# A change to a kernel

A Trainium2 kernel in Tile for eight cores. Each change is traced through the code before it is run; then its result is given, and at the end why.

## The inputs

From the reference program:

~~~python
kernel_name = 'mk_seq_postln_d2_jaxref_r8_3cc907'
~~~

The reference program's inputs, by name, type and shape, before any split over the cores:

~~~text
L0_attn_x: bfloat16 [4, 512, 128]
L0_attn_w_qkv: bfloat16 [128, 384]
L0_attn_wo: bfloat16 [128, 128]
L0_attn_lambda_q1: bfloat16 [8]
L0_attn_lambda_q2: bfloat16 [8]
L0_attn_lambda_k1: bfloat16 [8]
L0_attn_lambda_k2: bfloat16 [8]
L0_attn_norm_w: bfloat16 [16, 8]
L0_ffn_w_gate: bfloat16 [352, 128]
L0_ffn_w_up: bfloat16 [352, 128]
L0_ffn_w_down: bfloat16 [128, 352]
L1_attn_Wq: bfloat16 [128, 1024]
L1_attn_bq: bfloat16 [1024]
L1_attn_Wk: bfloat16 [128, 256]
L1_attn_bk: bfloat16 [256]
L1_attn_Wv: bfloat16 [128, 256]
L1_attn_bv: bfloat16 [256]
L1_attn_Wo: bfloat16 [1024, 128]
L1_attn_bo: bfloat16 [128]
L1_ffn_Wr: bfloat16 [128, 8]
L1_ffn_br: bfloat16 [8]
L1_ffn_ln_g: bfloat16 [128]
L1_ffn_ln_b: bfloat16 [128]
L1_ffn_W1: bfloat16 [8, 128, 512]
L1_ffn_b1: bfloat16 [8, 512]
L1_ffn_W2: bfloat16 [8, 512, 128]
L1_ffn_b2: bfloat16 [8, 128]
~~~

## The kernel

This version passes the check below. Parts that the changes do not touch are left out, as marked.

~~~python
import contextlib
import functools
import numpy as np
import ml_dtypes
import concourse.tile as tile
from concourse import bass, mybir
from concourse.libnrt import (
    TRN2_NUM_CORES_PER_NODE,
    PhysicalAddress,
    get_dma_mask_from_physical,
    logical_to_physical_core_id,
)
from concourse.kernels.custom_comms.operand import DstId, remote_transfer
F32 = mybir.dt.float32
F16 = mybir.dt.float16
BF = mybir.dt.bfloat16
I32 = mybir.dt.int32
AF = mybir.ActivationFunctionType
OP = mybir.AluOpType
AX = mybir.AxisListType
PS = bass.MemoryType.PSUM
NODE = TRN2_NUM_CORES_PER_NODE
def input_shard_spec():
    return {"L0_attn_x": (("core_a", "core_b"), None, None)}
@functools.cache
def routes(node_id_4):
    phys = [logical_to_physical_core_id(lg, node_id_4, trn_type="TRN2") for lg in range(NODE)]
    out = {}
    for lg, ps in enumerate(phys):
        first = lg - lg % 8
        row = []
        for r in range(8):
            pd = phys[first + r]
            m = get_dma_mask_from_physical(ps, pd)
            row.append((pd, [e for e in range(16) if m >> e & 1]))
        out[ps] = (lg % 8, row)
    return out
def consts():
# ... lines 39 to 46 left out
    csk = np.stack([cs[:, p.reshape(-1)] for p in pos])
    mask = np.stack([np.where(p[0].reshape(-1)[:, None] <= p[0, 0].reshape(-1)[None, :], 0.0, -1e30)
                     for p in pos]).astype(ml_dtypes.bfloat16)
    rr = np.arange(128) % 32
    mq = -((rr >= 8) & (rr < 12)).astype(np.float32)
    mk = -((rr >= 4) & (rr < 8)).astype(np.float32)
    w8 = np.tile(np.arange(8, 0, -1, dtype=np.float32), (128, 2))
    misc = np.concatenate([mq[:, None], mk[:, None], w8, (2.0 ** 14 * (rr == 12).astype(np.float32))[:, None]], 1)
    dup = np.tile(np.eye(64, dtype=np.float16), (2, 2))
    return eye, csk, mask, misc, dup
def kernel(tc: tile.TileContext, ins: dict, outs: list) -> None:
    nc = tc.nc
    ins = {k: v[tuple(slice(None) for _ in v.shape)] for k, v in ins.items()}
# ... lines 60 to 68 left out
    V, A, T, G, S = nc.vector, nc.scalar, nc.tensor, nc.gpsimd, nc.sync
    pid = nc.sync.partition_id()
    hf = pid % 2
    ET = mybir.EngineType
    with contextlib.ExitStack() as ctx:
        cp = ctx.enter_context(tc.sbuf_pool(name="cp", bufs=1))
        held = {}
        def sb(shape, dt, name):
            if name not in held:
                held[name] = cp.tile(shape, dt, name=name)
            return held[name]
        x_sb = sb([128, 4, 128], BF, "x_sb")
        A.dma_start(out=x_sb[:], in_=ins["L0_attn_x"][0].rearrange("(c p) e -> p c e", p=128))
        wq0 = sb([128, 3, 64], BF, "wq0")
        S.dma_start(out=wq0[:], in_=ins["L0_attn_w_qkv"].rearrange("p (s h k) -> p h s k", s=3, h=2)[:, bass.ds(hf, 1)].rearrange("p h s k -> p (h s) k"))
        eyeb = sb([128, 128], BF, "eyeb")
        A.dma_start(out=eyeb[:], in_=d_eyeb[:, :])
        msc = sb([128, 19], F32, "msc")
        S.dma_start(out=msc[:], in_=d_misc[:, :])
        dz = sb([128, 512], BF, "dz")
        V.memset(dz[:], 0.0)
        ones = sb([128, 256], BF, "ones")
# ... lines 91 to 98 left out
        A.activation(out=warm[:, 0:1], in_=warm[:, 1:2], func=AF.Exp)
        wg_raw = sb([88, 2, 4, 128], BF, "wg_raw")
        S.dma_start(out=wg_raw[:, 0], in_=ins["L0_ffn_w_gate"].rearrange("(c p) k -> p c k", p=88))
# ... lines 102 to 104 left out
        S.dma_start(out=wg_raw[:, 1], in_=ins["L0_ffn_w_up"].rearrange("(c p) k -> p c k", p=88))
        eyef = sb([128, 128], F32, "eyef")
        S.dma_start(out=eyef[:], in_=d_eye[:, :])
        wd_raw = sb([128, 352], BF, "wd_raw")
        S.dma_start(out=wd_raw[:], in_=ins["L0_ffn_w_down"][:, :])
        nw = sb([128, 64], BF, "nw")
        S.dma_start(out=nw[:], in_=ins["L0_attn_norm_w"].rearrange("(h a) d -> h a d", h=2)[bass.ds(hf, 1)].rearrange("h a d -> h (a d)").to_broadcast([128, 64]))
        wo0b = sb([128, 128], BF, "wo0b")
        S.dma_start(out=wo0b[:], in_=ins["L0_attn_wo"][:, :])
# ... lines 114 to 118 left out
        csk = sb([128, 4, 2, 64], F32, "csk")
        S.dma_start(out=csk[:].rearrange("p c w f -> p (c w f)"), in_=d_csk[bass.ds(hf, 1)].rearrange("h p f -> (h p) f"))
        msk = sb([128, 64], BF, "msk")
        S.dma_start(out=msk[:], in_=d_mask[bass.ds(hf, 1)].rearrange("h p f -> (h p) f"))
        eyeh = sb([128, 128], F16, "eyeh")
        S.dma_start(out=eyeh[:], in_=d_eyeh[:, :])
        duph = sb([128, 128], F16, "duph")
        S.dma_start(out=duph[:], in_=d_dup[:, :])
        wq1 = sb([128, 1024], BF, "wq1")
        S.dma_start(out=wq1[:], in_=ins["L1_attn_Wq"][:, :])
        wk1 = sb([128, 256], BF, "wk1")
        S.dma_start(out=wk1[:], in_=ins["L1_attn_Wk"][:, :])
        wv1 = sb([128, 256], BF, "wv1")
        S.dma_start(out=wv1[:], in_=ins["L1_attn_Wv"][:, :])
        wo1 = sb([128, 8, 128], BF, "wo1")
        S.dma_start(out=wo1[:], in_=ins["L1_attn_Wo"].rearrange("(c p) e -> p c e", p=128))
        brow = sb([128, 2816], BF, "brow")
        G.memset(brow[:], 0.0)
        bqk = brow[0:1, 0:2560].rearrange("p (h s d) -> p h s d", h=20, s=2)
        for h0, n, nm in ((0, 16, "L1_attn_bq"), (16, 4, "L1_attn_bk")):
            src = ins[nm].rearrange("(o h d) -> o h d", o=1, h=n)
            S.dma_start(out=bqk[:, h0:h0 + n, 0, :], in_=src)
            S.dma_start(out=bqk[:, h0:h0 + n, 1, 0:32], in_=src[:, :, 32:64])
            S.dma_start(out=bqk[:, h0:h0 + n, 1, 32:64], in_=src[:, :, 0:32])
        S.dma_start(out=brow[0:1, 2560:2816], in_=ins["L1_attn_bv"].unsqueeze(0))
        bob = sb([128, 128], BF, "bob")
        S.dma_start(out=bob[:], in_=ins["L1_attn_bo"].unsqueeze(0).to_broadcast([128, 128]))
        wrb = sb([128, 8], BF, "wrb")
        S.dma_start(out=wrb[:], in_=ins["L1_ffn_Wr"][:, :])
        brb = sb([128, 8], BF, "brb")
        S.dma_start(out=brb[:], in_=ins["L1_ffn_br"].unsqueeze(0).to_broadcast([128, 8]))
        gbr = sb([128, 2], BF, "gbr")
        S.dma_start(out=gbr[:, 0:1], in_=ins["L1_ffn_ln_g"].unsqueeze(1))
        S.dma_start(out=gbr[:, 1:2], in_=ins["L1_ffn_ln_b"].unsqueeze(1))
        b1r = sb([32, 128], BF, "b1r")
        S.dma_start(out=b1r[:], in_=ins["L1_ffn_b1"].rearrange("e (c f) -> (e c) f", f=128))
        b2r = sb([8, 128], BF, "b2r")
        S.dma_start(out=b2r[:], in_=ins["L1_ffn_b2"][:, :])
        w1 = sb([128, 8, 512], BF, "w1")
        S.dma_start(out=w1[:], in_=ins["L1_ffn_W1"].rearrange("e d f -> d e f"))
        w2 = sb([128, 8, 4, 128], BF, "w2")
        S.dma_start(out=w2[:], in_=ins["L1_ffn_W2"].rearrange("e (c f) d -> f e c d", f=128))
        wq2 = sb([128, 16, 2, 64], BF, "wq2")
        wqv = wq1[:].rearrange("p (h d) -> p h d", h=16)
        G.tensor_copy(out=wq2[:, :, 0, :], in_=wqv)
        G.tensor_copy(out=wq2[:, :, 1, 0:32], in_=wqv[:, :, 32:64])
        G.tensor_copy(out=wq2[:, :, 1, 32:64], in_=wqv[:, :, 0:32])
        wk2 = sb([128, 4, 2, 64], BF, "wk2")
        wkv = wk1[:].rearrange("p (h d) -> p h d", h=4)
        G.tensor_copy(out=wk2[:, :, 0, :], in_=wkv)
        G.tensor_copy(out=wk2[:, :, 1, 0:32], in_=wkv[:, :, 32:64])
        G.tensor_copy(out=wk2[:, :, 1, 32:64], in_=wkv[:, :, 0:32])
        gb = sb([128, 2], F32, "gb")
        G.tensor_copy(out=gb[:], in_=gbr[:])
        wrf = sb([128, 8], F32, "wrf")
        G.tensor_copy(out=wrf[:], in_=wrb[:])
        stg = nc.dram_tensor("stg", (2, 4, 2, 128, 128), BF)[:, :, :, :, :]
        for i in range(4):
            S.dma_start(out=stg[i // 2, 2 * (i % 2):2 * (i % 2) + 2].rearrange("c j p e -> (c j p e)").rearrange("(p f) -> p f", p=128), in_=dz[:])
        MG = 1.5 * 2.0 ** 22
        def quant(src, dst, nb, name, weight, E=None):
            E = E or V
            p = src.shape[0]
            am = cp.tile([p, nb], F32, name=name + "am")
            rr = cp.tile([p, nb], F32, name=name + "rr")
            ee = cp.tile([p, nb, 16], F32, name=name + "ee")
# ... lines 185 to 204 left out
        MA = (1.0 + 2.0 ** -10) * 2.0 ** 22
        def aquant(src, dst, nb, name):
            p = src.shape[0]
            am = sb([p, nb], F32, name + "am")
            rr = sb([p, nb], F32, name + "rr")
# ... lines 210 to 228 left out
        def run(g):
            for _ in g:
                pass
# ... lines 232 to 235 left out
        def ln_steps(make, z, os, name, twice=None):
            st = sb([128, 6], F32, name + "st")
            mv = sb([128, 2], F32, name + "mv")
            rs = sb([128, 2], F32, name + "rs")
            nr = 1 if twice is None else 2
            make(z)
            yield
            V.bn_stats(out=st[:], in_=z)
            yield
            V.bn_aggr(out=mv[:], in_=st[:])
            A.activation(out=rs[:, 0:1], in_=mv[:, 1:2], func=AF.Sqrt, bias=eps[:, 0:1], scale=1.0)
            if nr == 2:
                A.activation(out=rs[:, 1:2], in_=mv[:, 1:2], func=AF.Sqrt, bias=eps[:, 2:3], scale=1.0 + 1e-5)
            yield
            V.reciprocal(out=rs[:, 0:nr], in_=rs[:, 0:nr])
            yield
            if nr == 2:
                V.tensor_scalar(out=twice, in0=z, scalar1=mv[:, 0:1], scalar2=rs[:, 1:2], op0=OP.subtract, op1=OP.mult)
            for o in os:
                V.tensor_scalar(out=o, in0=z, scalar1=mv[:, 0:1], scalar2=rs[:, 0:1], op0=OP.subtract, op1=OP.mult)
            yield
        def unsafe(rd, n, name):
            a = sb([128, n], BF, name + "a")
            b = sb([128, n], BF, name + "b")
            f = sb([1, 1], F32, name + "f")
            fi = sb([1, 1], I32, name + "i")
            G.tensor_scalar(out=a[:], in0=rd, scalar1=1e18, scalar2=None, op0=OP.is_le)
            G.tensor_scalar(out=b[:], in0=rd, scalar1=1e-30, scalar2=None, op0=OP.is_ge)
            G.tensor_tensor(out=a[:], in0=a[:], in1=b[:], op=OP.mult)
            yield
            t = mtile()
            T.matmul(t[0:1, 0:n], lhsT=ones[:, 0:1], rhs=a[:], start=True, stop=True)
            yield
            V.tensor_reduce(out=f[:], in_=t[0:1, 0:n], axis=AX.X, op=OP.add)
            G.tensor_scalar(out=fi[:], in0=f[:], scalar1=-1.0, scalar2=128.0 * n, op0=OP.mult, op1=OP.add)
            yield
            return nc.values_load(fi[0:1, 0:1], min_val=0, max_val=128 * n)
        def finish(g):
            while True:
                try:
                    next(g)
                except StopIteration as e:
                    return e.value
# ... lines 279 to 282 left out
        on = sb([128, 8, 8, 4], F32, "on")
        ss = sb([128, 8, 4], F32, "ss")
        lt = sb([128, 2, 8], F32, "lt")
        ls = sb([128, 2], F32, "ls")
        lam = sb([128, 1], F32, "lam")
        nwf = sb([128, 8, 8], F32, "nwf")
        rd0 = sb([128, 4, 4, 4], F32, "rd0")
        rd1 = sb([128, 2, 16], F32, "rd1")
        wo0 = sb([128, 128], F32, "wo0")
        wgf = sb([88, 2, 32, 16], F32, "wgf")
        wdf = sb([128, 22, 16], F32, "wdf")
# ... lines 294 to 297 left out
        x2 = sb([128, 2, 128], F32, "x2")
# ... lines 299 to 302 left out
        ppool = pst.enter_context(tc.sbuf_pool(name="pp", bufs=4))
        ORD = {ET.PE, ET.Activation, ET.DVE}
        def stile(shape=(128, 2, 512), dt=F32):
            return pa.tile(list(shape), dt, name="s")
        def mtile(shape=(128, 512), dt=F32):
            return pm.tile(list(shape), dt, name="m")
        def dummies(n):
            d = stile()
            for i in range(n):
                T.matmul(d[:, i % 2, :], lhsT=dz[:, 0:128], rhs=dz[:], start=True, stop=True)
        def prime(f, after=None):
            A.activation(out=warm[:, 0:1], in_=warm[:, 1:2] if after is None else after, func=f)
        with tc.manual_schedule(engines=ORD):
            dmy = pa.tile([128, 2, 512], F32, name="s")
            for i in range(6):
                T.matmul(dmy[:, i % 2, :], lhsT=dz[:, 0:128], rhs=dz[:], start=True, stop=True)
            xtp = pm.tile([128, 4, 128], BF, name="m")
# ... lines 320 to 330 left out
            def qk_mm(t, s, ps):
                T.matmul(ps, lhsT=wst[:, s, t].rearrange("p a b -> p (a b)"), rhs=xT[:], start=True, stop=True)
            def qk_stack(t, s, ps, lo=0, hi=512):
                V.scalar_tensor_tensor(out=qk[:, s, t, lo:hi], in0=qk[:, s, t, lo:hi], scalar=msc[:, s:s + 1], in1=ps[:, lo:hi], op0=OP.mult, op1=OP.add)
            pq0 = pa.tile([128, 2, 512], F32, name="s")
            pk0 = pm.tile([128, 512], F32, name="m")
# ... lines 337 to 342 left out
            pv0 = pm.tile([128, 512], F32, name="m")
# ... lines 344 to 350 left out
            def lam_a():
                V.tensor_tensor(out=lt[:], in0=lamv[:, 0::2, :], in1=lamv[:, 1::2, :], op=OP.mult)
                V.tensor_reduce(out=ls[:], in_=lt[:], axis=AX.X, op=OP.add)
            def lam_work():
                V.scalar_tensor_tensor(out=lam[:], in0=ls[:, 1:2], scalar=-0.8, in1=ls[:, 0:1], op0=OP.add, op1=OP.subtract)
                V.tensor_scalar(out=nwf[:].rearrange("p h d -> p (h d)"), in0=nw[:], scalar1=0.2, scalar2=None, op0=OP.mult)
                V.tensor_copy(out=wo0[:], in_=wo0b[:])
            def qk_work(t, s):
                ps = pm.tile([128, 512], F32, name="m")
                qk_mm(t, s, ps[:])
                V.tensor_copy(out=qk[:, s, t, :], in_=ps[:])
                qk_stack(t, s, ps[:])
            def fin1(src):
                tp = pm.tile([128, 4, 4, 32], F32, name="m")
                for c in range(4):
                    T.transpose(tp[:, c].rearrange("p a b -> p (a b)"), src[:, 128 * c:128 * c + 128], eyef[:])
                return tp
            def fin2(t, tp, rd, sso, onwo, nwi):
                V.reciprocal(out=rd, in_=tp[:, :, :, 8])
                yield
# ... lines 371 to 383 left out
            def fin(t):
                h2 = slice(2 * t, 2 * t + 2)
                return fin2(t, fin1(osb[:, t]), rd0[:, t], ss[:, h2], onw[:, :, h2], nwf[:, h2])
            def w_tr(s):
                wt = pa.tile([128, 2, 512], F32, name="s")[:, 0, :]
                for c in range(4):
                    T.transpose(wt[:, 88 * c:88 * c + 88], wgf[:, s].rearrange("p (c b) k -> p c (b k)", c=4)[:, c, :], eyef[:88, :88])
                A.copy(out=wguT[:, s, :], in_=wt[:, 0:352])
            def wd_tr():
                wt = pa.tile([128, 2, 512], F32, name="s")[:, 0, :]
                wdv = wdf[:].rearrange("p b k -> p (b k)")
                for c in range(3):
                    kk = 128 if c < 2 else 96
                    T.transpose(wt[:kk, 128 * c:128 * c + 128], wdv[:, 128 * c:128 * c + kk], eyef[:])
                A.copy(out=wdT[:, 0:2, :], in_=wt[:, 0:256].rearrange("p (c f) -> p c f", c=2))
                A.copy(out=wdT[:96, 2, :], in_=wt[:96, 256:384])
# ... lines 400 to 403 left out
            def weave(*gs):
                gs = [iter(g) for g in gs]
                while gs:
                    for g in list(gs):
                        if next(g, StopIteration) is StopIteration:
                            gs.remove(g)
            def take(g, k):
                for _ in range(k):
                    yield next(g, None)
# ... lines 413 to 430 left out
            def s_mm(kc, qk_, rows=12):
                r = []
                for jj in range(2):
                    sp = pa.tile([128, 2, 512], F32, name="s")
                    for j2 in range(2):
                        j = 2 * jj + j2
                        T.matmul(sp[:, j2, :], lhsT=qk_[32 * j:32 * j + rows, 1, 128 * kc:128 * kc + 128], rhs=qk_[32 * j:32 * j + rows, 0, :],
                                 start=True, stop=True, tile_position=(32 * j, 0))
                    r.append(sp)
                return r
            def exps(cur):
                pts = []
                for jj in range(2):
                    pt = ppool.tile([128, 2, 512], F32, name="p")
                    A.activation(out=pt[:], in_=cur[jj][:], func=AF.Exp, scale=SC0)
                    pts.append(pt)
                return pts
            def pv_mm0(pv, kc, vs_, pts):
                for j in range(4):
                    T.matmul(pv[32 * j:32 * j + 32, :], lhsT=vs_[:, kc, j // 2, :], rhs=pts[j // 2][:, j % 2, :], start=(kc == 0), stop=(kc == 3),
                             tile_position=(0, 32 * j), skip_group_check=True)
            sps = s_mm(0, qk[:, :, 0])
            pv = None
            for k in range(16):
# ... lines 455 to 459 left out
                if kc == 0:
                    if t:
                        V.tensor_copy(out=osb[:, t - 1, :], in_=pv[:])
                    pv = pm.tile([128, 512], F32, name="m")
# ... lines 464 to 471 left out
            g3 = fin(3)
            next(g3)
            w_tr(0)
            w_tr(1)
            wd_tr()
            dummies(3)
            u0 = unsafe(rd0[:].rearrange("p t c j -> p (t c j)"), 64, "u0")
            next(u0)
            run(g3)
            z1 = sb([128, 2, 128], F32, "z1")
            def proj0(u=iter(()), warm_up=True):
                A.activation(out=ss[:], in_=ss[:], func=AF.Sqrt, bias=eps[:, 1:2], scale=0.125)
                V.reciprocal(out=ss[:], in_=ss[:])
                V.tensor_tensor(out=on[:], in0=onw[:], in1=ss[:].unsqueeze(1).to_broadcast([128, 8, 8, 4]), op=OP.mult)
                wop = stile()
                for j in range(2):
                    T.matmul(wop[:, j, 0:128], lhsT=on[:, 4 * j:4 * j + 4].rearrange("p d h c -> p (d h c)"), rhs=wo0[:], start=True, stop=True)
                next(u, None)
                if warm_up:
                    dummies(7)
                next(u, None)
                weave(*(ln_steps(lambda o, j=j: V.tensor_tensor(out=o, in0=wop[:, j, 0:128], in1=xo[:, j, :], op=OP.add), z1[:, j, :], [x1[:, j, :]], f"l1{j}") for j in range(2)))
            proj0(u0)
            flag0 = finish(u0)
        with tc.If(flag0 > 0, preferred_fallthrough_block=False):
            mm = sb([128, 2, 3, 128], F32, "hqT")[:].rearrange("p j c f -> p (j c f)")[:, 0:512].rearrange("p (c j r) -> p c j r", c=4, j=4)
            V.memset(mm, 0.0)
            qkl = sb([128, 16, 256], F16, "qs")[:, 0:4].rearrange("p (s h) q -> p s (h q)", s=2)
# ... lines 500 to 505 left out
            with tc.For_i(0, 4) as t:
# ... lines 507 to 524 left out
                run(fin2("l", fin1(osl), rdl[:], ssl[:], onl[:], nwl[:]))
                V.tensor_copy(out=ss[:, bass.ds(t * 2, 2), :], in_=ssl[:])
                V.tensor_copy(out=onw[:, :, bass.ds(t * 2, 2), :], in_=onl[:])
            proj0(warm_up=False)
        with tc.manual_schedule(engines=ORD):
            prime(AF.Silu, x1[:, 0, 0:1])
            dummies(8)
            x2T = sb([128, 256], F16, "x2T")
            xn2 = sb([128, 4, 2, 64], F16, "xn2")
            x2h = sb([128, 2, 128], F16, "x2h")
            x2p = sb([128, 256], F16, "x2p")
            xq = sb([128, 16, 16], F32, "xq")
            xqT = sb([128, 2, 128], F32, "xqT")
# ... lines 538 to 556 left out
            def hquant(j):
                V.tensor_tensor(out=hh_[:, j, :], in0=hh_[:, j, :], in1=gus[j][:, 1, 0:352], op=OP.mult)
                yield
                yield from aquant(hh_[:, j, :].rearrange("p (b k) -> p b k", k=16), hq[:, j, 0:22], 22, f"qh{j}")
            def down(j):
                ht = stile()
                hv = hq[:, j].rearrange("p b k -> p (b k)")
                for c in range(3):
                    T.transpose(ht[:, 0, 128 * c:128 * c + 128], hv[:, 128 * c:128 * c + 128], eyef[:])
                A.copy(out=hqT[:, j].rearrange("p c f -> p (c f)"), in_=ht[:, 0, 0:384])
                for c in range(3):
                    T.matmul(ht[:, 1, 0:128], lhsT=hqT[:, j, c, :], rhs=wdT[:, c, :], start=(c == 0), stop=(c == 2))
                return ht
            def ln2(j, ht):
                yield from ln_steps(lambda o: V.tensor_tensor(out=o, in0=ht[:, 1, 0:128], in1=x1[:, j, :], op=OP.add), z2[:, j, :], [x2h[:, j, :], x2[:, j, :]], f"l2{j}")
            h0, h1 = hquant(0), hquant(1)
            weave(take(h0, 5))
            weave(h0, take(h1, 5))
            d0 = down(0)
            run(h1)
# ... lines 577 to 587 left out
        with tc.collective(replica_groups=[list(range(8))], shared_outs=[x2p[:]], sems=1, stream="a", alternate_barrier_sems=True) as cc:
            for arm in tc.SwitchCoreId([mybir.EngineType.Pool], n=nsw):
# ... lines 590 to 593 left out
                cc.remote_dma_fused([remote_transfer(dst_ids=[DstId(rid=pa_.rid, pnc=pa_.pnc)], dma_engine_mask=sum(1 << e for e in eng),
                                                     remote_sem=cc.sems[0].sem, src=x2T[:], dst=x2p[:])])
            cc.wait_inc(cc.sems[0], 16, acquire=[x2p[:]])
        b1T = sb([128, 32], F32, "b1T")
        x2b = sb([128, 2, 128], F32, "x2b")
        G.tensor_tensor(out=x2b[:], in0=x2[:], in1=bob[:].unsqueeze(1).to_broadcast([128, 2, 128]), op=OP.add)
        qs = sb([128, 16, 256], F16, "qs")
        kc_ = sb([128, 4, 512], F16, "kc_")
        ks = sb([128, 4, 512], F16, "ks")
        v1 = sb([128, 4, 4, 65], F16, "v1")
        G.memset(v1[:], 1.0)
        P01 = sb([128, 16, 2, 256], BF, "P01")
        P23 = sb([128, 16, 2, 128], BF, "P23")
        G.memset(P01[:, :, 1, 0:64], 0.0)
        G.memset(P23[:, :, 1, 0:64], 0.0)
        z3 = sb([128, 2, 128], F32, "z3")
        x3 = sb([128, 2, 128], F32, "x3")
        ao = sb([128, 2, 16, 64], F16, "ao")
        aoT = sb([128, 4, 4, 128], F16, "aoT")
        xnb = sb([128, 2, 128], BF, "xnb")
        with tc.manual_schedule(engines=ORD):
            bp = mtile((128, 64), BF)
            T.transpose(bp[:, 32:64], b1r[:], eyeb[:32, :32])
            V.tensor_copy(out=b1T[:], in_=bp[:, 32:64])
            cskf = csk[:].rearrange("p c w f -> p (c w f)")
            def q_mm(kv):
                t = stile()
                for i in range(4):
                    h = 4 * kv + i
                    o = t[:, i // 2, 256 * (i % 2):256 * (i % 2) + 256]
                    T.matmul(o, lhsT=wq2[:, h].rearrange("p s d -> p (s d)"), rhs=x2T[:], start=True, stop=False)
                    T.matmul(o, lhsT=brow[:, 128 * h:128 * h + 128], rhs=ones[:], start=False, stop=True)
                return t
            def q_rope(kv, t):
                V.tensor_tensor(out=qs[:, 4 * kv:4 * kv + 4, :].rearrange("p h (c f) -> p h c f", c=4), in0=t[:].rearrange("p b (h c f) -> p (b h) c f", h=2, c=4),
                                in1=csk[:, :, 0, :].unsqueeze(1).to_broadcast([128, 4, 4, 64]), op=OP.mult)
            def k_mm(kv2, t, w):
                for i in range(2):
                    kv = 2 * kv2 + i
                    o = t[:, i, :].rearrange("p (c w f) -> p c w f", c=4, w=2)[:, :, w, :]
                    T.matmul(o, lhsT=wk2[:, kv].rearrange("p s d -> p (s d)"), rhs=(x2T if w == 0 else x2p)[:], start=(w == 0), stop=False, skip_group_check=True)
                    T.matmul(o, lhsT=brow[:, 2048 + 128 * kv:2176 + 128 * kv], rhs=ones[:], start=False, stop=True, skip_group_check=True)
            def k_rope(kv, t):
                V.tensor_tensor(out=kc_[:, kv, :], in0=t[:, kv % 2, :], in1=cskf, op=OP.mult)
            def k_dup(kv):
                d = mtile()
                T.matmul(d[:], lhsT=duph[:], rhs=kc_[:, kv, :], start=True, stop=True)
                A.copy(out=ks[:, kv, :], in_=d[:])
            def v_mm(c2):
                t = mtile((128, 2, 256))
                for i in range(2):
                    T.matmul(t[:, i, :], lhsT=xn2[:, 2 * c2 + i].rearrange("p w f -> p (w f)"), rhs=wv1[:], start=True, stop=False)
                    T.matmul(t[:, i, :], lhsT=ones[:, 0:128], rhs=brow[:, 2560:2816], start=False, stop=True)
                return t
            def v_ev(c2, t):
                A.copy(out=v1[:, 2 * c2:2 * c2 + 2, :, 0:64], in_=t[:].rearrange("p c (h d) -> p c h d", h=4))
            def s_part(o, kv, h0, nh, c, ng=None):
                qs_, ks_ = (qs, ks) if ng is None else (qsl, ksl)
                nq = 256 - 64 * c
                o2 = o[:, 0:nh * nq].rearrange("p (h q) -> p h q", h=nh)
                T.matmul(o2[:, :, 0:64], lhsT=eyeb[:], rhs=msk[:].unsqueeze(1).to_broadcast([128, nh, 64]), start=True, stop=False, skip_group_check=True)
                T.matmul(o2, lhsT=ks_[:, kv, 128 * c:128 * c + 128], rhs=qs_[:, h0:h0 + nh, 64 * c:256], start=False, stop=ng is None, skip_group_check=True)
                if ng is not None:
                    T.matmul(o2, lhsT=onef[:], rhs=ng[:, h0:h0 + nh, 64 * c:256], start=False, stop=True, skip_group_check=True)
            def s_exp(kv, c, ng=None):
                h0 = 4 * kv
                t = stile()
                if c < 2:
                    nq = 256 - 64 * c
                    for b in range(2):
                        s_part(t[:, b, :], kv, h0 + 2 * b, 2, c, ng)
                    A.activation(out=P01[:, h0:h0 + 4, c, 64 * c:256].rearrange("p (b h) q -> p b h q", b=2),
                                 in_=t[:, :, 0:2 * nq].rearrange("p b (h q) -> p b h q", h=2), func=AF.Exp, scale=0.125)
                else:
                    for b in range(2):
                        s_part(t[:, b, :], kv, h0, 4, 2 + b, ng)
                    for b in range(2):
                        nq = 128 - 64 * b
                        A.activation(out=P23[:, h0:h0 + 4, b, 64 * b:128], in_=t[:, b, 0:4 * nq].rearrange("p (h q) -> p h q", h=4), func=AF.Exp, scale=0.125)
            def pv_mm(kv, j, v1=v1):
                o = mtile((128, 4, 65))
                for i in range(4):
                    h = 4 * kv + i
                    nck = 2 if j == 0 else 4
                    for c in range(nck):
                        lp = P01[:, h, c, 128 * j:128 * j + 128] if c < 2 else P23[:, h, c - 2, :]
                        T.matmul(o[:, i, :], lhsT=lp, rhs=v1[:, c, kv, :], start=(c == 0), stop=(c == nck - 1))
                return o
            def pv_norm(kv, j, o, rd1=rd1):
                rr = rd1[:, j, 4 * kv:4 * kv + 4]
                V.reciprocal(out=rr, in_=o[:, :, 64])
                V.tensor_tensor(out=ao[:, j, 4 * kv:4 * kv + 4, :], in0=o[:, :, 0:64], in1=rr.unsqueeze(2).to_broadcast([128, 4, 64]), op=OP.mult)
            def a_tr(kv):
                t = mtile((128, 4, 128), F16)
                for j in range(2):
                    for i in range(2):
                        T.transpose(t[:, 2 * j + i, :], ao[:, j, 4 * kv + 2 * i:4 * kv + 2 * i + 2, :].rearrange("p h d -> p (h d)"), eyeh[:])
                return t
            def a_ev(kv, t):
                V.tensor_copy(out=aoT[:, kv], in_=t[:])
            def wo_mm(wop, kv):
                for i in range(2):
                    for j in range(2):
                        T.matmul(wop[:, j, 0:128], lhsT=aoT[:, kv, 2 * j + i, :], rhs=wo1[:, 2 * kv + i, :], start=(kv == 0 and i == 0), stop=(kv == 3 and i == 1))
            def ln3(wop):
                weave(*(ln_steps(lambda o, j=j: V.tensor_tensor(out=o, in0=wop[:, j, 0:128], in1=x2b[:, j, :], op=OP.add), z3[:, j, :], [x3[:, j, :]], f"l3{j}", xnb[:, j, :]) for j in range(2)))
            tq = q_mm(0)
            ka, kb = stile(), stile()
            k_mm(0, ka, 0)
            k_mm(1, kb, 0)
# ... lines 704 to 715 left out
            k_rope(2, kb)
            k_rope(3, kb)
            s_exp(0, 1)
            nxt = None
            for kv in range(4):
                if kv < 3:
                    k_dup(kv + 1)
                    tq = q_mm(kv + 1)
                    q_rope(kv + 1, tq)
                s_exp(kv, 2)
                if kv < 3:
                    s_exp(kv + 1, 0)
                o0 = pv_mm(kv, 0)
                pv_norm(kv, 0, o0)
                if kv < 3:
                    s_exp(kv + 1, 1)
                o1 = pv_mm(kv, 1)
                pv_norm(kv, 1, o1)
                if kv == 3:
                    u1 = unsafe(rd1[:].rearrange("p j h -> p (j h)"), 32, "u1")
                    next(u1)
                    wop = stile()
                    for k2 in range(3):
                        wo_mm(wop, k2)
                ta = a_tr(kv)
                a_ev(kv, ta)
            prime(AF.Sqrt)
            wo_mm(wop, 3)
            next(u1)
            dummies(6)
            next(u1)
            ln3(wop)
            flag1 = finish(u1)
        with tc.If(flag1 > 0, preferred_fallthrough_block=False):
            qsl = qk[:, 0, 0:2].rearrange("p b (h q) -> p (b h) q", h=2)
            ksl = qk[:, 1, 0:1]
            v1l = sb([128, 4, 1, 65], F16, "v1l")
            rdm = sb([128, 2, 4], F32, "rdm")
            onef = sb([4, 128], F32, "onef")
            V.memset(onef[:], 1.0)
            m1 = sb([64, 4, 4], F32, "m1")
            n1 = osb[0:4, 2, 0:256]
            ng = osb[0:4, 0:2].rearrange("p b (h q) -> p (b h) q", h=2)
            with tc.For_i(0, 4) as kv:
                V.tensor_copy(out=qsl, in_=qs[:, bass.ds(kv * 4, 4), :])
                V.tensor_copy(out=ksl, in_=ks[:, bass.ds(kv, 1), :])
                V.tensor_copy(out=v1l[:], in_=v1[:, :, bass.ds(kv, 1), :])
                for h in range(4):
# ... lines 764 to 772 left out
                V.tensor_scalar(out=n1, in0=mt[0:4, 0:256], scalar1=-1.0, scalar2=None, op0=OP.mult)
                V.tensor_tensor(out=ng, in0=n1.unsqueeze(1).to_broadcast([4, 4, 256]), in1=eyef[0:4, 0:4].unsqueeze(2).to_broadcast([4, 4, 256]), op=OP.mult)
                for c in range(3):
                    s_exp(0, c, ng)
                for j in range(2):
                    pv_norm(0, j, pv_mm(0, j, v1l), rdm)
                V.tensor_copy(out=aoT[:, bass.ds(kv, 1)].rearrange("p o a b -> p (o a) b"), in_=a_tr(0)[:])
            wop = stile()
            for kv in range(4):
                wo_mm(wop, kv)
            ln3(wop)
        pst.close()
        z4 = sb([128, 2, 128], F32, "z4")
        xf = sb([128, 2, 128], BF, "xf")
        with tc.psum_pool(name="ph", bufs=5) as ph, tc.psum_pool(name="py", bufs=3) as py, tc.sbuf_pool(name="hp", bufs=3) as hp, \
                tc.manual_schedule(engines=ORD):
            def ytile(shape, dt=F32):
                return py.tile(list(shape), dt, name="y")
            def warmup(n):
                d = ph.tile([128, 512], F32, name="h")
                for i in range(n):
                    T.matmul(d[:], lhsT=dz[:, 0:128], rhs=dz[:], start=True, stop=True)
# ... lines 795 to 837 left out
            def late():
                otp = ytile([8, 2, 128], BF)
                for j in range(2):
                    T.transpose(otp[:, j, :], ohb[:, j, :], eyeb[:])
                A.copy(out=ohT[:], in_=otp[:])
                yield
                b2p = ytile([128, 2, 128])
                for j in range(2):
                    T.matmul(b2p[:, j, :], lhsT=ohT[:, j, :], rhs=b2r[:], start=True, stop=True)
                V.tensor_tensor(out=x3b[:], in0=b2p[:], in1=x3[:], op=OP.add)
                yield
            def hidden(e, side=iter(())):
                hs = hp.tile([128, 4, 256], BF, name="h")
                t = [ph.tile([128, 2, 256], F32, name="h") for _ in range(2)]
# ... lines 852 to 861 left out
            def second(e, hs):
                yp = ytile([128, 2, 128])
                for j in range(2):
                    for f in range(4):
                        T.matmul(yp[:, j, :], lhsT=hs[:, f, 128 * j:128 * j + 128], rhs=w2[:, e, f, :], start=(f == 0), stop=(f == 3))
                return yp
            def acc(e, yp):
                for j in range(2):
                    V.scalar_tensor_tensor(out=z4[:, j, :], in0=yp[:, j, :], scalar=oh[:, j, e:e + 1], in1=(z4 if e else x3b)[:, j, :], op0=OP.mult, op1=OP.add)
# ... lines 871 to 897 left out
~~~

## The check

Each version is built for the chip and then run in the instruction-level simulator with its race detector on. The run must end, and the outputs must be finite and agree with the reference within bounds. A version can fail by a data race, a semaphore race, a deadlock, NaN or inf, wrong values, a read of memory that it has not written, or a refusal by the build. The simulator fills memory that was never written with NaN and refuses most reads of bytes that still belong to an earlier tile. Tile gives a tile its slot at its first write; tiles of one tag take their slots in the order in which the code first writes them, while other ready work may be reordered; a deadlock over slots is found when the kernel is built.

## Change 1, to the kernel above

~~~diff
--- before.py
+++ after.py
@@ -132,15 +132,15 @@
         S.dma_start(out=wv1[:], in_=ins["L1_attn_Wv"][:, :])
         wo1 = sb([128, 8, 128], BF, "wo1")
         S.dma_start(out=wo1[:], in_=ins["L1_attn_Wo"].rearrange("(c p) e -> p c e", p=128))
-        brow = sb([128, 2816], BF, "brow")
-        G.memset(brow[:], 0.0)
-        bqk = brow[0:1, 0:2560].rearrange("p (h s d) -> p h s d", h=20, s=2)
-        for h0, n, nm in ((0, 16, "L1_attn_bq"), (16, 4, "L1_attn_bk")):
-            src = ins[nm].rearrange("(o h d) -> o h d", o=1, h=n)
-            S.dma_start(out=bqk[:, h0:h0 + n, 0, :], in_=src)
-            S.dma_start(out=bqk[:, h0:h0 + n, 1, 0:32], in_=src[:, :, 32:64])
-            S.dma_start(out=bqk[:, h0:h0 + n, 1, 32:64], in_=src[:, :, 0:32])
-        S.dma_start(out=brow[0:1, 2560:2816], in_=ins["L1_attn_bv"].unsqueeze(0))
+        brow = sb([24, 2, 64], BF, "brow")
+        for h0, n, nm in ((0, 16, "L1_attn_bq"), (16, 4, "L1_attn_bk"), (20, 4, "L1_attn_bv")):
+            src = ins[nm].rearrange("(h d) -> h d", h=n)
+            S.dma_start(out=brow[h0:h0 + n, 0, :], in_=src)
+            if h0 < 20:
+                S.dma_start(out=brow[h0:h0 + n, 1, 0:32], in_=src[:, 32:64])
+                S.dma_start(out=brow[h0:h0 + n, 1, 32:64], in_=src[:, 0:32])
+            else:
+                S.dma_start(out=brow[h0:h0 + n, 1, :], in_=src)
         bob = sb([128, 128], BF, "bob")
         S.dma_start(out=bob[:], in_=ins["L1_attn_bo"].unsqueeze(0).to_broadcast([128, 128]))
         wrb = sb([128, 8], BF, "wrb")
@@ -254,14 +254,20 @@
             for o in os:
                 V.tensor_scalar(out=o, in0=z, scalar1=mv[:, 0:1], scalar2=rs[:, 0:1], op0=OP.subtract, op1=OP.mult)
             yield
-        def unsafe(rd, n, name):
+        def unsafe(v, n, name, op, bound, low=None):
             a = sb([128, n], BF, name + "a")
             b = sb([128, n], BF, name + "b")
             f = sb([1, 1], F32, name + "f")
             fi = sb([1, 1], I32, name + "i")
-            G.tensor_scalar(out=a[:], in0=rd, scalar1=1e18, scalar2=None, op0=OP.is_le)
-            G.tensor_scalar(out=b[:], in0=rd, scalar1=1e-30, scalar2=None, op0=OP.is_ge)
-            G.tensor_tensor(out=a[:], in0=a[:], in1=b[:], op=OP.mult)
+            G.tensor_scalar(out=a[:], in0=v, scalar1=bound, scalar2=None, op0=op)
+            if low is None:
+                G.tensor_scalar(out=b[:], in0=v, scalar1=1e-30, scalar2=None, op0=OP.is_ge)
+                G.tensor_tensor(out=a[:], in0=a[:], in1=b[:], op=OP.mult)
+            else:
+                for w in (256, 128, 64, 32, 16, 8, 4):
+                    G.tensor_tensor(out=low[:, 0:w], in0=low[:, 0:w], in1=low[:, w:2 * w], op=OP.min)
+                G.tensor_scalar(out=b[0:1, 0:4], in0=low[:, 0:4], scalar1=1e-25, scalar2=None, op0=OP.is_ge)
+                G.tensor_tensor(out=a[0:1, 0:4], in0=a[0:1, 0:4], in1=b[0:1, 0:4], op=OP.mult)
             yield
             t = mtile()
             T.matmul(t[0:1, 0:n], lhsT=ones[:, 0:1], rhs=a[:], start=True, stop=True)
@@ -287,7 +293,6 @@
         lam = sb([128, 1], F32, "lam")
         nwf = sb([128, 8, 8], F32, "nwf")
         rd0 = sb([128, 4, 4, 4], F32, "rd0")
-        rd1 = sb([128, 2, 16], F32, "rd1")
         wo0 = sb([128, 128], F32, "wo0")
         wgf = sb([88, 2, 32, 16], F32, "wgf")
         wdf = sb([128, 22, 16], F32, "wdf")
@@ -475,7 +480,7 @@
             w_tr(1)
             wd_tr()
             dummies(3)
-            u0 = unsafe(rd0[:].rearrange("p t c j -> p (t c j)"), 64, "u0")
+            u0 = unsafe(rd0[:].rearrange("p t c j -> p (t c j)"), 64, "u0", OP.is_le, 1e18)
             next(u0)
             run(g3)
             z1 = sb([128, 2, 128], F32, "z1")
@@ -528,7 +533,17 @@
             proj0(warm_up=False)
         with tc.manual_schedule(engines=ORD):
             prime(AF.Silu, x1[:, 0, 0:1])
-            dummies(8)
+            b1T = sb([128, 32], F32, "b1T")
+            bcol = sb([128, 24], F32, "bcol")
+            bvb = sb([128, 4, 128], BF, "bvb")
+            bos = sb([128, 128], F32, "bos")
+            bp = mtile((128, 64), BF)
+            T.transpose(bp[:, 32:64], b1r[:], eyeb[:32, :32])
+            T.transpose(bp[:, 0:24], brow[:].rearrange("h s d -> h (s d)"), eyeb[:24, :24])
+            A.copy(out=b1T[:], in_=bp[:, 32:64])
+            A.copy(out=bcol[:], in_=bp[:, 0:24])
+            G.tensor_copy(out=bvb[:], in_=bcol[:, 20:24].unsqueeze(2).to_broadcast([128, 4, 128]))
+            dummies(9)
             x2T = sb([128, 256], F16, "x2T")
             xn2 = sb([128, 4, 2, 64], F16, "xn2")
             x2h = sb([128, 2, 128], F16, "x2h")
@@ -569,6 +584,11 @@
                 return ht
             def ln2(j, ht):
                 yield from ln_steps(lambda o: V.tensor_tensor(out=o, in0=ht[:, 1, 0:128], in1=x1[:, j, :], op=OP.add), z2[:, j, :], [x2h[:, j, :], x2[:, j, :]], f"l2{j}")
+            bop = mtile((128, 128))
+            for c in range(8):
+                T.matmul(bop[:], lhsT=bvb[:, c // 2, :], rhs=wo1[:, c, :], start=(c == 0), stop=(c == 7))
+            A.copy(out=bos[:], in_=bop[:])
+            G.tensor_tensor(out=bos[:], in0=bos[:], in1=bob[:], op=OP.add)
             h0, h1 = hquant(0), hquant(1)
             weave(take(h0, 5))
             weave(h0, take(h1, 5))
@@ -594,47 +614,41 @@
                 cc.remote_dma_fused([remote_transfer(dst_ids=[DstId(rid=pa_.rid, pnc=pa_.pnc)], dma_engine_mask=sum(1 << e for e in eng),
                                                      remote_sem=cc.sems[0].sem, src=x2T[:], dst=x2p[:])])
             cc.wait_inc(cc.sems[0], 16, acquire=[x2p[:]])
-        b1T = sb([128, 32], F32, "b1T")
         x2b = sb([128, 2, 128], F32, "x2b")
-        G.tensor_tensor(out=x2b[:], in0=x2[:], in1=bob[:].unsqueeze(1).to_broadcast([128, 2, 128]), op=OP.add)
+        G.tensor_tensor(out=x2b[:], in0=x2[:], in1=bos[:].unsqueeze(1).to_broadcast([128, 2, 128]), op=OP.add)
         qs = sb([128, 16, 256], F16, "qs")
         kc_ = sb([128, 4, 512], F16, "kc_")
         ks = sb([128, 4, 512], F16, "ks")
-        v1 = sb([128, 4, 4, 65], F16, "v1")
-        G.memset(v1[:], 1.0)
-        P01 = sb([128, 16, 2, 256], BF, "P01")
-        P23 = sb([128, 16, 2, 128], BF, "P23")
-        G.memset(P01[:, :, 1, 0:64], 0.0)
-        G.memset(P23[:, :, 1, 0:64], 0.0)
+        v1 = sb([128, 4, 4, 128], F16, "v1")
+        G.memset(v1[:, :, :, 64:128], 1.0)
+        P = sb([128, 4, 2560], BF, "P")
+        PO = (0, 1024, 1792, 2304)
         z3 = sb([128, 2, 128], F32, "z3")
         x3 = sb([128, 2, 128], F32, "x3")
-        ao = sb([128, 2, 16, 64], F16, "ao")
-        aoT = sb([128, 4, 4, 128], F16, "aoT")
+        aoT = sb([128, 4, 2, 256], F16, "aoT")
         xnb = sb([128, 2, 128], BF, "xnb")
+        acc = sb([128, 4, 3], F32, "acc")
+        low = sb([1, 4, 512], BF, "low")
         with tc.manual_schedule(engines=ORD):
-            bp = mtile((128, 64), BF)
-            T.transpose(bp[:, 32:64], b1r[:], eyeb[:32, :32])
-            V.tensor_copy(out=b1T[:], in_=bp[:, 32:64])
             cskf = csk[:].rearrange("p c w f -> p (c w f)")
             def q_mm(kv):
                 t = stile()
                 for i in range(4):
                     h = 4 * kv + i
-                    o = t[:, i // 2, 256 * (i % 2):256 * (i % 2) + 256]
-                    T.matmul(o, lhsT=wq2[:, h].rearrange("p s d -> p (s d)"), rhs=x2T[:], start=True, stop=False)
-                    T.matmul(o, lhsT=brow[:, 128 * h:128 * h + 128], rhs=ones[:], start=False, stop=True)
+                    T.matmul(t[:, i // 2, 256 * (i % 2):256 * (i % 2) + 256], lhsT=wq2[:, h].rearrange("p s d -> p (s d)"), rhs=x2T[:], start=True, stop=True)
                 return t
             def q_rope(kv, t):
-                V.tensor_tensor(out=qs[:, 4 * kv:4 * kv + 4, :].rearrange("p h (c f) -> p h c f", c=4), in0=t[:].rearrange("p b (h c f) -> p (b h) c f", h=2, c=4),
-                                in1=csk[:, :, 0, :].unsqueeze(1).to_broadcast([128, 4, 4, 64]), op=OP.mult)
+                for i in range(4):
+                    h = 4 * kv + i
+                    V.scalar_tensor_tensor(out=qs[:, h, :].rearrange("p (c f) -> p c f", c=4), in0=t[:, i // 2, 256 * (i % 2):256 * (i % 2) + 256].rearrange("p (c f) -> p c f", c=4),
+                                           scalar=bcol[:, h:h + 1], in1=csk[:, :, 0, :], op0=OP.add, op1=OP.mult)
             def k_mm(kv2, t, w):
                 for i in range(2):
                     kv = 2 * kv2 + i
                     o = t[:, i, :].rearrange("p (c w f) -> p c w f", c=4, w=2)[:, :, w, :]
-                    T.matmul(o, lhsT=wk2[:, kv].rearrange("p s d -> p (s d)"), rhs=(x2T if w == 0 else x2p)[:], start=(w == 0), stop=False, skip_group_check=True)
-                    T.matmul(o, lhsT=brow[:, 2048 + 128 * kv:2176 + 128 * kv], rhs=ones[:], start=False, stop=True, skip_group_check=True)
+                    T.matmul(o, lhsT=wk2[:, kv].rearrange("p s d -> p (s d)"), rhs=(x2T if w == 0 else x2p)[:], start=(w == 0), stop=(w == 1), skip_group_check=True)
             def k_rope(kv, t):
-                V.tensor_tensor(out=kc_[:, kv, :], in0=t[:, kv % 2, :], in1=cskf, op=OP.mult)
+                V.scalar_tensor_tensor(out=kc_[:, kv, :], in0=t[:, kv % 2, :], scalar=bcol[:, 16 + kv:17 + kv], in1=cskf, op0=OP.add, op1=OP.mult)
             def k_dup(kv):
                 d = mtile()
                 T.matmul(d[:], lhsT=duph[:], rhs=kc_[:, kv, :], start=True, stop=True)
@@ -642,8 +656,7 @@
             def v_mm(c2):
                 t = mtile((128, 2, 256))
                 for i in range(2):
-                    T.matmul(t[:, i, :], lhsT=xn2[:, 2 * c2 + i].rearrange("p w f -> p (w f)"), rhs=wv1[:], start=True, stop=False)
-                    T.matmul(t[:, i, :], lhsT=ones[:, 0:128], rhs=brow[:, 2560:2816], start=False, stop=True)
+                    T.matmul(t[:, i, :], lhsT=xn2[:, 2 * c2 + i].rearrange("p w f -> p (w f)"), rhs=wv1[:], start=True, stop=True)
                 return t
             def v_ev(c2, t):
                 A.copy(out=v1[:, 2 * c2:2 * c2 + 2, :, 0:64], in_=t[:].rearrange("p c (h d) -> p c h d", h=4))
@@ -656,45 +669,33 @@
                 if ng is not None:
                     T.matmul(o2, lhsT=onef[:], rhs=ng[:, h0:h0 + nh, 64 * c:256], start=False, stop=True, skip_group_check=True)
             def s_exp(kv, c, ng=None):
+                t = stile()
                 h0 = 4 * kv
-                t = stile()
                 if c < 2:
                     nq = 256 - 64 * c
                     for b in range(2):
                         s_part(t[:, b, :], kv, h0 + 2 * b, 2, c, ng)
-                    A.activation(out=P01[:, h0:h0 + 4, c, 64 * c:256].rearrange("p (b h) q -> p b h q", b=2),
-                                 in_=t[:, :, 0:2 * nq].rearrange("p b (h q) -> p b h q", h=2), func=AF.Exp, scale=0.125)
+                    A.activation(out=P[:, kv, PO[c]:PO[c] + 4 * nq].rearrange("p (b f) -> p b f", b=2), in_=t[:, :, 0:2 * nq], func=AF.Exp, scale=0.125, accum_out=acc[:, kv, c:c + 1])
                 else:
                     for b in range(2):
                         s_part(t[:, b, :], kv, h0, 4, 2 + b, ng)
-                    for b in range(2):
-                        nq = 128 - 64 * b
-                        A.activation(out=P23[:, h0:h0 + 4, b, 64 * b:128], in_=t[:, b, 0:4 * nq].rearrange("p (h q) -> p h q", h=4), func=AF.Exp, scale=0.125)
-            def pv_mm(kv, j, v1=v1):
-                o = mtile((128, 4, 65))
-                for i in range(4):
-                    h = 4 * kv + i
-                    nck = 2 if j == 0 else 4
-                    for c in range(nck):
-                        lp = P01[:, h, c, 128 * j:128 * j + 128] if c < 2 else P23[:, h, c - 2, :]
-                        T.matmul(o[:, i, :], lhsT=lp, rhs=v1[:, c, kv, :], start=(c == 0), stop=(c == nck - 1))
+                    A.activation(out=P[:, kv, PO[2]:2560], in_=t[:].rearrange("p b f -> p (b f)")[:, 0:768], func=AF.Exp, scale=0.125, accum_out=acc[:, kv, c:c + 1])
+            def pv_mm(kv, v1=v1):
+                o = stile()
+                for b in range(2):
+                    for c in range(4):
+                        nq = 256 - 64 * c
+                        T.matmul(o[:, b, :].rearrange("p (h q) -> p h q", h=2)[:, :, 64 * c:256], lhsT=v1[:, c, kv, :],
+                                 rhs=P[:, kv, PO[c] + 2 * b * nq:PO[c] + 2 * (b + 1) * nq].rearrange("p (h q) -> p h q", h=2),
+                                 start=(c == 0), stop=(c == 3), skip_group_check=True)
                 return o
-            def pv_norm(kv, j, o, rd1=rd1):
-                rr = rd1[:, j, 4 * kv:4 * kv + 4]
-                V.reciprocal(out=rr, in_=o[:, :, 64])
-                V.tensor_tensor(out=ao[:, j, 4 * kv:4 * kv + 4, :], in0=o[:, :, 0:64], in1=rr.unsqueeze(2).to_broadcast([128, 4, 64]), op=OP.mult)
-            def a_tr(kv):
-                t = mtile((128, 4, 128), F16)
-                for j in range(2):
-                    for i in range(2):
-                        T.transpose(t[:, 2 * j + i, :], ao[:, j, 4 * kv + 2 * i:4 * kv + 2 * i + 2, :].rearrange("p h d -> p (h d)"), eyeh[:])
-                return t
-            def a_ev(kv, t):
-                V.tensor_copy(out=aoT[:, kv], in_=t[:])
+            def pv_norm(kv, o):
+                for i in range(2):
+                    V.tensor_tensor(out=aoT[64 * i:64 * i + 64, kv], in0=o[0:64, :, 256 * i:256 * i + 256], in1=o[64:128, :, 256 * i:256 * i + 256], op=OP.divide)
             def wo_mm(wop, kv):
                 for i in range(2):
                     for j in range(2):
-                        T.matmul(wop[:, j, 0:128], lhsT=aoT[:, kv, 2 * j + i, :], rhs=wo1[:, 2 * kv + i, :], start=(kv == 0 and i == 0), stop=(kv == 3 and i == 1))
+                        T.matmul(wop[:, j, 0:128], lhsT=aoT[:, kv, i, 128 * j:128 * j + 128], rhs=wo1[:, 2 * kv + i, :], start=(kv == 0 and i == 0), stop=(kv == 3 and i == 1))
             def ln3(wop):
                 weave(*(ln_steps(lambda o, j=j: V.tensor_tensor(out=o, in0=wop[:, j, 0:128], in1=x2b[:, j, :], op=OP.add), z3[:, j, :], [x3[:, j, :]], f"l3{j}", xnb[:, j, :]) for j in range(2)))
             tq = q_mm(0)
@@ -716,42 +717,39 @@
             k_rope(2, kb)
             k_rope(3, kb)
             s_exp(0, 1)
-            nxt = None
+            wop = None
             for kv in range(4):
                 if kv < 3:
                     k_dup(kv + 1)
                     tq = q_mm(kv + 1)
                     q_rope(kv + 1, tq)
                 s_exp(kv, 2)
+                G.tensor_tensor(out=low[:, kv], in0=P[0:1, kv, 0:512], in1=P[0:1, kv, 512:1024], op=OP.min)
+                if kv:
+                    G.tensor_tensor(out=low[:, kv], in0=low[:, kv], in1=low[:, kv - 1], op=OP.min)
                 if kv < 3:
                     s_exp(kv + 1, 0)
-                o0 = pv_mm(kv, 0)
-                pv_norm(kv, 0, o0)
+                o = pv_mm(kv)
+                pv_norm(kv, o)
                 if kv < 3:
                     s_exp(kv + 1, 1)
-                o1 = pv_mm(kv, 1)
-                pv_norm(kv, 1, o1)
-                if kv == 3:
-                    u1 = unsafe(rd1[:].rearrange("p j h -> p (j h)"), 32, "u1")
-                    next(u1)
-                    wop = stile()
-                    for k2 in range(3):
-                        wo_mm(wop, k2)
-                ta = a_tr(kv)
-                a_ev(kv, ta)
             prime(AF.Sqrt)
-            wo_mm(wop, 3)
+            wop = stile()
+            for kv in range(4):
+                wo_mm(wop, kv)
+            u1 = unsafe(acc[:].rearrange("p k c -> p (k c)"), 12, "u1", OP.is_le, 1e30, low[:, 3])
             next(u1)
-            dummies(6)
+            next(u1)
+            dummies(5)
             next(u1)
             ln3(wop)
             flag1 = finish(u1)
         with tc.If(flag1 > 0, preferred_fallthrough_block=False):
             qsl = qk[:, 0, 0:2].rearrange("p b (h q) -> p (b h) q", h=2)
             ksl = qk[:, 1, 0:1]
-            v1l = sb([128, 4, 1, 65], F16, "v1l")
-            rdm = sb([128, 2, 4], F32, "rdm")
+            v1l = sb([128, 4, 1, 128], F16, "v1l")
             onef = sb([4, 128], F32, "onef")
+            ao = kc_[:].rearrange("p k (b q) -> p k b q", b=2)
             V.memset(onef[:], 1.0)
             m1 = sb([64, 4, 4], F32, "m1")
             n1 = osb[0:4, 2, 0:256]
@@ -774,9 +772,9 @@
                 V.tensor_tensor(out=ng, in0=n1.unsqueeze(1).to_broadcast([4, 4, 256]), in1=eyef[0:4, 0:4].unsqueeze(2).to_broadcast([4, 4, 256]), op=OP.mult)
                 for c in range(3):
                     s_exp(0, c, ng)
-                for j in range(2):
-                    pv_norm(0, j, pv_mm(0, j, v1l), rdm)
-                V.tensor_copy(out=aoT[:, bass.ds(kv, 1)].rearrange("p o a b -> p (o a) b"), in_=a_tr(0)[:])
+                pv_norm(0, pv_mm(0, v1l))
+                V.tensor_copy(out=ao[:, bass.ds(kv, 1)], in_=aoT[:, 0:1])
+            V.tensor_copy(out=aoT[:], in_=ao[:])
             wop = stile()
             for kv in range(4):
                 wo_mm(wop, kv)
~~~

### Trace

1. The hunks, in order.
- `brow` shrinks from `[128, 2816]` to `[24, 2, 64]`, loses its memset and is filled by DMAs.
- `unsafe` takes an operator, a bound and an optional `low` row. `rd1` goes, and `u0` passes the old test.
- `b1T` and the new `bcol` and `bvb` come from transposes into an `m` tile `bp`. A second `m` tile, `bop`, takes eight matmuls.
- `x2b` adds `bos` instead of `bob`.
- `v1` widens to 128 columns. `P01`/`P23` become `P [128, 4, 2560]`, `aoT` becomes `[128, 4, 2, 256]`, and `acc` and `low` are new.
- `q_mm`, `k_mm` and `v_mm` lose their bias matmuls; `q_rope` and `k_rope` add `bcol`.
- `s_exp` packs `P` and writes `accum_out`. `pv_mm` swaps its operands into an `s` tile. `pv_norm` divides. `a_tr` and `a_ev` go.
- The loop, the flag and the fallback follow.

2. Is all of `brow` written before its transpose? The DMAs fill rows 0 to 15, 16 to 19 and 20 to 23. Slot `1` gets the swapped halves for q and k, and a plain copy for v, so all 24 by 128 elements are written. The transpose to `bp[:, 0:24]` is bf16, starts aligned and has an even count, so its two-byte pairs fall on whole words. `b1r` goes to `bp[:, 32:64]`, which is disjoint. `A.copy` then fills `b1T` and `bcol`.

3. Is the v bias equivalent? `bcol[64*s+d, 20+kv]` holds `bv[kv, d]`. Chunk `c` of `wo1` covers heads 2c and 2c+1, whose kv index is `c // 2`, matching `bvb[:, c // 2, :]`. The chain runs start at c=0, stop at c=7, in one bank, and every output row is bv times Wo. Softmax weights sum to one, so adding this through `bos` is the same sum. `G` touches only SBUF here, since `A.copy` evacuates `bop` first.

4. Do the q and k biases land correctly? `wq2` is stacked (s, d), and `bcol[:, h]` has the same stacking with the half swap. The old code added the bias before the csk product. `op0=OP.add, op1=OP.mult` keeps that order. Each such instruction has one PSUM input, an SBUF scalar and an SBUF `in1`. For `k_mm`, w=0 starts the bank; w=1, without start, finds its columns' bits clear and overwrites. That closes.

5. Does the packing of `P` agree between writer and reader? For c=0, nq=256 and the range is 0 to 1024. For c=1, nq=192 and the range is 1024 to 1792. For c=2 and 3 the flat `[0:768]` puts 512 values at 1792 and 256 at 2304, ending at 2560. The reader at c=3, b=1 takes 2304+128 to 2304+256, which is heads 2 and 3. At c=1, b=1 it takes 1024+384 to 1024+768. The second bank of the last `s` tile is written for 256 columns, and exactly those are read.

6. Does `pv_mm` accumulate soundly? Bank b is started at c=0 over all 512 columns. Later chunks add to columns 64c to 256 of each head, where the bits are set. The two b groups use different banks. The lhsT is `v1[:, c, kv, :]`: columns 0 to 63 come from `v_ev`, 64 to 127 from the memset. So `o[0:64]` holds numerators and `o[64:128]` holds replicated denominators.

7. Is the new `pv_norm` legal? Its line is `V.tensor_tensor(out=aoT[64 * i:64 * i + 64, kv], in0=o[0:64, :, 256 * i:256 * i + 256], in1=o[64:128, :, 256 * i:256 * i + 256], op=OP.divide)`. `o` is `stile()` from pool `pa`, a matmul target and therefore PSUM. Both tensor inputs are in PSUM. The Trainium skill, page "PSUM — Partial Sum Buffer", allows a VectorE instruction at most one tensor input from PSUM; given two, the chip reads the second as zeros and reports no error. Neither exemption applies: `in1` is not a pointer scalar, and the op is not a match pair. The removed version wrote the reciprocal to `rd1` in SBUF first, so its multiply had a single PSUM input. For kv=0, i=0 both operands are `[64, 2, 256]`, so the shapes agree and the rule is the issue. Read as zeros, the divisor would give inf or NaN.

8. Could the differing start partitions, 0 and 64, be a separate fault? The two-quadrant hang concerns two SBUF tensor inputs, and these are in PSUM. It does not apply. The layout agrees with its reader: `aoT[64*i+d, kv, b, q]` is head 4kv+2b+i, and `wo_mm` pairs index b with `wo1[:, 2 * kv + i]`.

9. Does the new flag count? `acc` has 12 columns, each written by `accum_out` for its kv and c before `unsafe` reads it. `low[:, kv]` is the minimum of key row 0 over heads and queries, chained to `low[:, 3]`, then halved from 256 to 4. `b[0:1, 0:4]` is written before it is read. A clean total is 128 times 12, matching `128.0 * n`. The three `next` calls and `finish` still match the yields. The later `def acc(e, yp)` rebinds the name only after the last `s_exp` call.

10. Is there a slot cycle or a lack of space? `wop` is taken only after the loop, and each `o` is freed by its two divides. SBUF falls: `P` is 20480 bytes against 24576 for the old pair, and `brow` and `ao` shrink or go. In the fallback, `ao` views `kc_`, whose last reader was `k_dup`; all four kv parts are written before the copy back to `aoT`.

11. Weighing. Data flow, indices, accumulation and the flag all hold. The fault is step 7, which is on every schedule since it is in the main loop. As an operand the hardware rules do not allow, it would most naturally be met as a refusal at build. If the build lets it through and the simulator copies the chip, inf or NaN follows; if neither models the rule, the version would pass. The forecast is a refusal by the build.

Verdict before the run: the build refuses it (chance of passing: 35 in 100).

### Result

The version was refused by the build.

~~~text
AssertionError: tensor_tensor on nc.gpsimd: min with in0 dt.bfloat16, in1 dt.bfloat16 and out dt.bfloat16 has no Pool-engine datapath: with a floating-point out the Pool engine runs only pow, or add, subtract and mult on floating-point inputs (neuron-cc: NCC_IBIR766 "the Pool engine only supports pow/add/subtract/mult for float TensorTensor", or NCC_IXCG966 / NCC_IXCG083 when in0 is a 32- or 64-bit integer); use nc.vector.tensor_tensor
~~~

## Trying a fix

The message refuses a bf16 `min` issued as `nc.gpsimd.tensor_tensor`: with a floating-point output the Pool engine runs only pow, add, subtract and mult. Change 1 added three such lines on `G`. The first reached is `low[:, kv]` over the halves of `P[0:1, kv]`, after `s_exp(0, 2)`; the chained `min` and the halving loop in `unsafe` carry the same slip. A repair can move the minima to an engine that has `min`; all operands are SBUF, so `V` serves. The refusal comes before the first `pv_norm(kv, o)`, so the fault of trace step 7, two PSUM tensor inputs in one VectorE instruction, was never reached. It is mended too: the reciprocal of `o[64:128]` goes to SBUF, and the product has one PSUM input.

~~~diff
--- before.py
+++ after.py
@@ -266,5 +266,5 @@
             else:
                 for w in (256, 128, 64, 32, 16, 8, 4):
-                    G.tensor_tensor(out=low[:, 0:w], in0=low[:, 0:w], in1=low[:, w:2 * w], op=OP.min)
+                    V.tensor_tensor(out=low[:, 0:w], in0=low[:, 0:w], in1=low[:, w:2 * w], op=OP.min)
                 G.tensor_scalar(out=b[0:1, 0:4], in0=low[:, 0:4], scalar1=1e-25, scalar2=None, op0=OP.is_ge)
                 G.tensor_tensor(out=a[0:1, 0:4], in0=a[0:1, 0:4], in1=b[0:1, 0:4], op=OP.mult)
@@ -691,6 +691,8 @@
                 return o
             def pv_norm(kv, o):
+                rden = sb([64, 2, 512], F32, "rden")
+                V.reciprocal(out=rden[:], in_=o[64:128])
                 for i in range(2):
-                    V.tensor_tensor(out=aoT[64 * i:64 * i + 64, kv], in0=o[0:64, :, 256 * i:256 * i + 256], in1=o[64:128, :, 256 * i:256 * i + 256], op=OP.divide)
+                    V.tensor_tensor(out=aoT[64 * i:64 * i + 64, kv], in0=o[0:64, :, 256 * i:256 * i + 256], in1=rden[:, :, 256 * i:256 * i + 256], op=OP.mult)
             def wo_mm(wop, kv):
                 for i in range(2):
@@ -725,7 +727,7 @@
                     q_rope(kv + 1, tq)
                 s_exp(kv, 2)
-                G.tensor_tensor(out=low[:, kv], in0=P[0:1, kv, 0:512], in1=P[0:1, kv, 512:1024], op=OP.min)
+                V.tensor_tensor(out=low[:, kv], in0=P[0:1, kv, 0:512], in1=P[0:1, kv, 512:1024], op=OP.min)
                 if kv:
-                    G.tensor_tensor(out=low[:, kv], in0=low[:, kv], in1=low[:, kv - 1], op=OP.min)
+                    V.tensor_tensor(out=low[:, kv], in0=low[:, kv], in1=low[:, kv - 1], op=OP.min)
                 if kv < 3:
                     s_exp(kv + 1, 0)
~~~

No `min` is left on `G` in the printed lines, and each product in `pv_norm` now has one PSUM and one SBUF input, both from partition 0. `rden` adds 4096 bytes per partition, within the roughly 5 KiB that the change frees. The minima read `P` after its exponentials, and no engine order forms a cycle. The remaining risk is a later fault never reached before, in `accum_out`, the fallback or the left-out lines; a pass is more likely than not. Chance of passing: 73 in 100.

The patched version passed the check.

The run confirms that with the minima on `V` the build accepts the version and the outputs agree; the patched version was not run on a chip. It does not prove the `pv_norm` hunk alone, since the divide was never tried after the minima moved. The patch cures the fault. It gives up the minima on Pool, now in the ordered Vector queue, and the single-instruction divide, for `rden` and a reciprocal.

## Why change 1 failed

The deciding rule comes from the message: a floating-point `tensor_tensor` on Pool has a short list of operations, and a minimum is not among them. Before the change, `unsafe` turned values into 0/1 flags with `OP.is_le` and `OP.is_ge` in `G.tensor_scalar` and combined them with `OP.mult`, which Pool accepts.

The second rule is that of the Trainium skill, page "PSUM — Partial Sum Buffer", which step 7 gives. The old kernel kept to it through `rd1` in SBUF. No run shows whether the build enforces it.

On a chip. The build refuses this version, so no program exists and nothing reaches a chip.

The trace in hindsight. The forecast of a refusal was right, but its cause was not: the decision rested on step 7, the two PSUM inputs of the divide. The build stopped before it traced that line, so whether it would refuse the divide stays open. The patched version no longer has it.

Step 9 described the minimum chain and its halving but never tested whether Pool has that operation. Its "`low[:, kv]` is the minimum of key row 0 over heads and queries" is also false: that line takes the elementwise minimum of the two halves of 1024 values, heads 0 and 1 against heads 2 and 3, and leaves 512 values; the queries are only folded later, by the halving. This did not cause the refusal.

Step 11: "Data flow, indices, accumulation and the flag all hold" is false: the flag's `OP.min` on `G` is refused.

Step 11: "The fault is step 7" is false as a statement of what stopped this build.

To carry over. When a change adds a `tensor_tensor` on `G`, check its operation and dtypes first: with a floating-point output only pow, or add, subtract and mult on floating-point inputs, is accepted, and min is refused.
